# A change to a kernel

A Trainium2 kernel in raw Bass. Each change is traced through the code before it is run; then its result is given, and at the end why.

## The inputs

The reference program's inputs, by name, type and shape:

~~~text
x: float32 [12500, 128]
src: int32 [412500]
dst: int32 [412500]
edge_attr_64: float32 [412500, 64]
L0_gnn_W_in: float32 [128, 128]
L0_gnn_b_in: float32 [128]
L0_gnn_W_out: float32 [128, 128]
L0_gnn_b_out: float32 [128]
L0_gnn_w_ih: float32 [384, 256]
L0_gnn_w_hh: float32 [384, 128]
L0_gnn_b_ih: float32 [384]
L0_gnn_b_hh: float32 [384]
L1_gnn_W1: float32 [320, 128]
L1_gnn_b1: float32 [128]
L1_gnn_W2: float32 [128, 128]
L1_gnn_b2: float32 [128]
L1_gnn_Wa: float32 [64, 1]
L1_gnn_ba: float32 [1]
~~~

## The kernel

This version passes the check below. Parts that the changes do not touch are left out, as marked.

~~~python
import concourse.bass as bass
from concourse import mybir
import numpy as np
F32 = mybir.dt.float32
I32 = mybir.dt.int32
BF16 = mybir.dt.bfloat16
ALU = mybir.AluOpType
ACT = mybir.ActivationFunctionType
AXX = mybir.AxisListType.X
P = 128
N, D, E, BOND = 12500, 128, 412500, 64
NB = -(-N // P)
# ... lines 13 to 15 left out
BK = HU * HV
TP = 125
TT = E // TP
assert TP * TT == E and BK >= NB
RING = 16
# ... lines 21 to 24 left out
assert SLOTS >= (E + NB * (P - 1)) // P
SG = 27
SCOLS = P * SG
assert SCOLS >= SLOTS + RING
HS = SLOTS // 2
SIDE = HS * P
A_TURNS, B_TURNS = 112, 110
S_TURNS = A_TURNS + B_TURNS
assert A_TURNS * RING >= (SIDE + NB * (P - 1)) // P
assert B_TURNS * RING >= (E - SIDE + 2 * NB * (P - 1)) // P
SG_S = A_TURNS * RING // P
S_COLS = 2 * P * SG_S
assert S_COLS >= S_TURNS * RING + RING
QW = 4
QUADROWS = QW * P
QPS = 5
QSTEPS = HS // HALF
QSIDE = QSTEPS // 2 * QPS
assert QSIDE >= (SIDE + NB * (QUADROWS - 1)) // QUADROWS
assert QSIDE >= (E - SIDE + NB * (P - 1) + NB * (QUADROWS - 1)) // QUADROWS
SG_Q = 5
Q_COLS = QSIDE + P * SG_Q
assert P * SG_Q >= QSIDE + QPS
MIX = 16
assert MIX >= HALF + QPS and (QSTEPS + 1) * MIX <= S_COLS
HC, CG = 110, 5
HSTEPS = TT // HC
assert HSTEPS * HC == TT and HSTEPS % 2 == 0 and HC % CG == 0 and CG * HU <= P
PT = 10
PIECES = 3 * D
XW = PIECES // 2
IDS = BOND
XS = IDS + 2
REC = XS + D + 1
WIN = REC - BOND
SRC_NONE, DST_NONE = NB * P, 16000
# ... lines 61 to 66 stand in the diff
CROWS = 110
RINGW = 8800
class Chain:
    def __init__(self, engine, sem):
        self.engine, self.sem, self.base, self.turn, self.per, self.n = engine, sem, 0, 0, 0, 0
    def loop(self, turn, per):
        self.turn, self.per, self.n = turn, per, 0
    def end(self, turns):
        assert self.n == self.per, (self.n, self.per)
        self.base += turns * self.per
        self.turn, self.per, self.n = 0, 0, 0
    def mark(self, instruction):
        instruction.then_inc(self.sem, 1)
        self.n += 1
        if self.per == 0:
            self.base += 1
            self.n = 0
            return self.base
        return self.n
    def wait(self, mark=None):
        if self.per == 0:
            self.engine.wait_ge(self.sem, self.base if mark is None else mark)
        else:
            mark = self.n if mark is None else mark
            self.engine.wait_ge(self.sem, self.turn * self.per + (self.base + mark))
    def link(self, instruction):
        self.mark(instruction)
        self.wait()
class Core:
    def __init__(self, nc, ins, out):
        self.nc, self.ins, self.out = nc, ins, out
        def sb(name, shape, dt=F32):
# ... lines 99 to 101 left out
        self.ident = self.consts[:, P:2 * P]
# ... lines 103 to 106 left out
        self.before = sb("before", [P, P], BF16)
        self.after = sb("after", [P, P], BF16)
        self.ident_b = sb("ident_b", [P, P], BF16)
        self.ones = sb("ones", [P, P], BF16)
        self.ones_f = sb("ones_f", [P, P])
# ... lines 112 to 115 left out
        self.p3_b = self.p3_flat.bitcast(BF16).rearrange("p (b d) -> p b d", d=PIECES)
        self.acc = sb("acc", [P, NB + 1, D + 1])
        self.acc_flat = self.acc[:, :, :].rearrange("p a b -> p (a b)")
        self.ring = sb("ring", [P, RINGW])
# ... lines 120 to 129 left out
        self.sum_out = self.p3_flat[:, 0:(NB + 1) * (D + 1)].rearrange("p (b d) -> p b d", d=D + 1)
        self.spare = self.p3_flat[:, (NB + 1) * (D + 1):(NB + 1) * XW]
        self.bank = [nc.alloc_psum_tensor(f"bank{n}", [P, 512], F32) for n in range(8)]
        self.iota_p = self.bank[7][:, 0:P]
        def dram(name, shape, dt=F32):
            return nc.dram_tensor(name, shape, dt).ap()
# ... lines 136 to 138 left out
        self.x_pad = dram("x_padded", [NPAD, D])
# ... lines 140 to 151 left out
    def part(self, first, words):
        return self.ring[:, first:first + words]
    def sem(self, name):
        self.stage_sems.append(self.nc.alloc_semaphore(name))
        return self.stage_sems[-1]
    def sems(self, name, n):
        return [self.sem(f"{name}{k}") for k in range(n)]
    def weight(self, n, width=D, part=P):
        return self.w[0:part, n * D:n * D + width]
W_IN, W_OUT, W_IH1, W_IH2, W_HH, W_1A, W_1B, W_2, W_1C, W_A = 0, 1, 2, 5, 8, 11, 12, 13, 14, 15
B_IH, B_HH, B_1 = 0, 3, 6
def load_constants_and_count(c):
    nc, ins = c.nc, c.ins
# ... lines 165 to 167 left out
    s_flag, s_cs, s_step, s_viol = c.sem("flag_sum"), c.sem("counts_copied"), c.sem("count_steps"), c.sem("violations")
# ... lines 169 to 173 left out
    after = scratch[:, 7000:7000 + TT // 2].bitcast(BF16)
# ... lines 175 to 189 left out
    with nc.Block() as block:
        @block.sync
        def _(sp):
            sp.dma_start(raw[:, 0, 0:TT], ins["src"].rearrange("(p t) -> p t", p=TP)).then_inc(s_ids, 16)
            sp.dma_start(raw[:, 1, 0:TT], ins["dst"].rearrange("(p t) -> p t", p=TP)).then_inc(s_ids, 16)
            sp.wait_ge(s_fill, 1)
            with nc.allow_non_contiguous_dma(reason="one id per partition"):
                sp.dma_start(raw[0:TP - 1, 1, TT:TT + 1],
                             ins["dst"].rearrange("(p t) -> p t", p=TP)[1:TP, 0:1]).then_inc(s_edge, 16)
            sp.wait_ge(s_pads, 1)
            sp.dma_start(c.ids_d[E:E + P, :], pad_ids).then_inc(s_out, 16)
            for edges in c.edges:
                sp.dma_start(edges[SIDE:SIDE + QUADROWS, :].rearrange("(p k) r -> p k r", k=QW),
                             blank.unsqueeze(1).to_broadcast([P, QW, REC])).then_inc(s_out, 16)
            sp.dma_start(c.bond_d[E:E + P, :], blank_x[:, 0:BOND]).then_inc(s_out, 16)
            sp.dma_start(c.x_pad[N:NPAD, :], blank_x[0:NPAD - N, :]).then_inc(s_out, 16)
# ... lines 206 to 296 left out
def make_slot_tables(c, jobs, label):
    nc = c.nc
    s_in, s_step, s_made, s_out = (c.sem(label + "_counts_in"), c.sem(label + "_steps"), c.sem(label + "_made"),
# ... lines 300 to 304 left out
    upto, zero, rest = c.part(0, BK), c.part(128, BK), c.part(256, BK)
    with nc.Block() as block:
# ... lines 307 to 321 left out
        def _(dve):
            step = Chain(dve, s_step)
            step.link(nc.vector.memset(zero, 0.0))
            for k, (row, slotno, tables, col, limit, shift_by) in enumerate(jobs):
# ... lines 326 to 329 left out
                nodes = c.part(512, sg).bitcast(BF16)[:, 0:sg]
# ... lines 331 to 357 left out
def sort_by_dst(c):
    nc = c.nc
    s_step, s_h, s_rank, s_pos = c.sem("sort_steps"), c.sem("sort_hot"), c.sem("sort_ranks"), c.sem("sort_positions")
    s_run, s_go, s_bond = c.sem("sort_run_in"), c.sem("sort_go"), c.sem("sort_bonds_in")
# ... lines 362 to 439 left out
    s_in, s_hi, s_rem, s_mid, s_low, s_zero = (c.sem("x_in"), c.sem("x_high"), c.sem("x_rest"), c.sem("x_mid"),
                                               c.sem("x_low"), c.sem("x_zero"))
# ... lines 442 to 485 left out
def sum_in_first(c):
    nc = c.nc
    s_tab, s_ready, s_zero, s_step, s_go = (c.sem("p_tables"), c.sem("p_iota"), c.sem("p_zeroed"), c.sem("p_steps"),
                                            c.sem("p_go"))
# ... lines 490 to 493 left out
    PAIRS, BANKS, W = RING // 2, 4, D + 1
    gath = c.part(0, RING * W).rearrange("p (k r) -> p k r", k=RING)
    top = RING * W
# ... lines 497 to 630 left out
def sort_records(c):
    nc = c.nc
    s_tab, s_run, s_first, s_step = c.sem("r_tables"), c.sem("r_run_in"), c.sem("r_first"), c.sem("r_steps")
    s_ids, s_bond, s_sc = c.sems("r_ids_in", RING), c.sems("r_bonds_in", RING), c.sems("r_scattered", RING)
    s_idf, s_hot, s_t, s_tc = c.sem("r_ids_read"), c.sem("r_hot"), c.sem("r_turned"), c.sem("r_turned_copied")
    s_rank, s_read, s_x, s_xv, s_pos, s_go = (c.sem("r_ranks"), c.sem("r_ranks_read"), c.sem("r_x_done"),
                                              c.sem("r_x_copied"), c.sem("r_positions"), c.sem("r_go"))
    QUADS, BK1 = RING // QUAD, NB + 1
    rec = c.part(0, RING * REC).rearrange("p (k r) -> p k r", k=RING)
    top = RING * REC
# ... lines 641 to 659 left out
    turned = [c.bank[1 + n][:, 0:QUAD * P // 2].bitcast(BF16).rearrange("p (k b) -> p k b", k=QUAD) for n in range(2)]
    found = [c.bank[3 + n][:, :].rearrange("p (k d) -> p k d", k=QUAD) for n in range(2)]
    with nc.Block() as block:
# ... lines 663 to 696 left out
        def _(dve):
# ... lines 698 to 719 left out
            def place(i, q):
                g, ks = q // 2, slice(QUAD * q, QUAD * (q + 1))
                dve.wait_ge(s_rank, i * QUADS + (q + 1))
                for j in range(QUAD):
                    nc.vector.tensor_tensor_reduce(
                        junk[:, j, :], ranks[:, j, :], hist[g][:, QUAD * q % HALF + j, :], 1.0, 0.0, ALU.mult, ALU.add,
                        posf[:, q, j:j + 1]).then_inc(s_read, 1)
                for k in range(QUAD * q, QUAD * (q + 1)):
                    dve.wait_ge(s_sc[k], 16 * i)
                dve.wait_ge(s_read, i * RING + QUAD * (q + 1))
                nc.vector.tensor_copy(pos[:, ks], posf[:, q, :]).then_inc(s_pos, 1)
# ... lines 731 to 739 left out
        def _(pe):
# ... lines 741 to 743 left out
            def count(weights, j, q):
                hot_src = hist[q // 2][:, QUAD * q % HALF + j, :]
                return nc.tensor.matmul(ranks[:, j, :], weights[:, :], hot_src, start=False, stop=False,
                                        skip_group_check=True)
# ... lines 748 to 823 left out
def sum_rest(c):
    nc = c.nc
    s_zero, s_step, s_go = c.sem("s_zeroed"), c.sem("s_steps"), c.sem("s_go")
# ... lines 827 to 830 left out
    PAIRS, IN_BANKS, W = RING // 2, 2, D + 1
    GROUPS = ((0, 3), (3, QPS))
    gath = c.part(0, RING * W).rearrange("p (k r) -> p k r", k=RING)
    top = RING * W
# ... lines 835 to 845 left out
    with nc.Block() as block:
        @block.sync
        def _(sp):
            def load_ids(u, g):
                starts = slot_values(c, mybir.EngineType.SP, D_STARTS, u * HALF + HS, HALF)
                sp.wait_ge(s_idx, u + 1)
                for k, start in zip(range(g * HALF, (g + 1) * HALF), starts):
                    sp.dma_start(ids[:, k, :], c.ids_d[bass.ds(start, P), :]).then_inc(s_ids[g], 16)
# ... lines 854 to 872 left out
        def _(dve):
            step = Chain(dve, s_step)
            nc.vector.memset(gath[:, :, D:W], 1.0).then_inc(s_zero, 1)
            nc.vector.memset(c.sum_out, 0.0).then_inc(s_zero, 1)
            dve.wait_ge(s_zero, 2)
            def prepare_in(i, g, ahead=0):
                a, b = g * HALF, (g + 1) * HALF
                dve.wait_ge(s_ids[g], i * (16 * HALF) + 16 * HALF * (ahead + 1))
# ... lines 881 to 883 left out
                step.wait()
                nc.vector.tensor_tensor(hot_in[:, a:b, :], lo_in.unsqueeze(2).to_broadcast([P, HALF, P]),
                                        c.iota_p.unsqueeze(1).to_broadcast([P, HALF, P]), ALU.is_equal).then_inc(s_hot_in, 1)
            def prepare_out(i, g, h, ahead=0):
                a, b = GROUPS[h]
                lo = lo_out[:, a * QW:b * QW]
                dve.wait_ge(s_win[2 * g + h], i * (16 * (b - a)) + 16 * (b - a) * (ahead + 1))
# ... lines 891 to 897 left out
            def add_in(u, r, blocks):
                dve.wait_ge(s_agg_in, u * (PAIRS // 2) + (PAIRS + r + 1))
                for k in range(2 * r, 2 * r + 2):
                    to = c.acc[:, bass.ds(blocks[k], 1), :].rearrange("p o d -> p (o d)")
                    dve.wait_ge(s_acc_in, u * HALF + (k + 2 * IN_BANKS))
                    nc.vector.tensor_tensor(to, in_bank[r % IN_BANKS][:, k % 2 * W:(k % 2 + 1) * W], to,
                                            ALU.add).then_inc(s_acc_in, 1)
            def add_out(u, j, blocks):
                dve.wait_ge(s_agg_out, u * QPS + (2 * QPS + j + 1))
                to = c.sum_out[:, bass.ds(blocks[HALF + j], 1), :].rearrange("p o d -> p (o d)")
                dve.wait_ge(s_acc_out, u * QPS + (j + QPS))
                nc.vector.tensor_tensor(to, out_bank[j], to, ALU.add).then_inc(s_acc_out, 1)
# ... lines 910 to 933 left out
        def _(pool):
            pool.wait_ge(s_zero, 2)
            with pool.Fori(0, HS // RING) as i:
                for g in range(2):
                    pool.wait_ge(s_idx, i * 2 + (g + 3))
                    pool.wait_ge(s_agg_in, i * PAIRS + PAIRS // 2 * (g + 1))
                    pool.sem_inc(s_go, 1)
                    for k in range(g * HALF, (g + 1) * HALF):
                        pool.indirect_dma_start(
                            out=gath[:, k, 0:D], out_offset=None, in_=c.ins["x"],
# ... lines 944 to 946 left out
        def _(pe):
            pe.sem_inc(s_idx, 2)
            pe.sem_inc(s_agg_in, PAIRS)
            pe.sem_inc(s_agg_out, 2 * QPS)
            pe.sem_inc(s_acc_in, 2 * IN_BANKS)
            pe.sem_inc(s_acc_out, QPS)
            pe.wait_ge(s_zero, 2)
            def sum_out(u, g, j):
                for h, (a, b) in enumerate(GROUPS):
                    if j == a:
                        pe.wait_ge(s_hot_out, u * 2 + (h + 1))
                pe.wait_ge(s_acc_out, u * QPS + (j + 1))
                for k in range(QW):
                    last = nc.tensor.matmul(out_bank[j], hot_out[:, j * QW + k, :], win[:, g * QPS + j, k, 2:2 + W],
                                            start=(k == 0), stop=(k == QW - 1))
                last.then_inc(s_agg_out, 1)
            def sum_in(i, g, r):
                u = 2 * i + g
                if r == 0:
                    pe.wait_ge(s_hot_in, u + 1)
                pe.wait_ge(s_acc_in, u * HALF + (2 * r + 2))
                for k in range(2 * r, 2 * r + 2):
                    pe.wait_ge(s_g[g * HALF + k], 16 * i + 16)
                    last = nc.tensor.matmul(in_bank[r % IN_BANKS][:, k % 2 * W:(k % 2 + 1) * W], hot_in[:, g * HALF + k, :],
                                            gath[:, g * HALF + k, :], start=True, stop=True)
                last.then_inc(s_agg_in, 1)
            with pe.Fori(0, QSTEPS // 2) as i:
                for g in range(2):
                    u = 2 * i + g
                    sum_out(u, g, 0)
                    sum_in(i, g, 0)
                    sum_out(u, g, 1)
                    sum_out(u, g, 2)
                    sum_in(i, g, 1)
                    sum_out(u, g, 3)
                    sum_in(i, g, 2)
                    sum_out(u, g, 4)
                    sum_in(i, g, 3)
# ... lines 985 to 1037 stand in the diff
            step = Chain(dve, s_step)
# ... lines 1039 to 1130 stand in the diff
            nc.tensor.matmul(c.bank[2][:, 0:3 * D], col_in, c.weight(W_IH1, 3 * D), start=True, stop=False,
                             skip_group_check=True)
            nc.tensor.matmul(c.bank[2][:, 0:3 * D], col_out, c.weight(W_IH2, 3 * D), start=False, stop=False,
                             skip_group_check=True)
            nc.tensor.matmul(c.bank[2][:, 0:2 * D], third, row(B_HH, 2 * D), start=False, stop=False,
                             skip_group_check=True)
# ... lines 1137 to 1218 stand in the diff
                for n in range(2):
                    b = 2 * i + n
# ... lines 1221 to 1227 stand in the diff
                pool.wait_ge(s_hout[n], 8 * NB)
                pool.wait_ge(s_qout[n], 8 * NB)
def messages(c):
    nc = c.nc
    s_zero, s_step, s_go = c.sem("m_zeroed"), c.sem("m_steps"), c.sem("m_go")
    s_ld, s_g = c.sems("m_loaded", RING), c.sems("m_gathered", RING)
    s_idx, s_hot, s_t, s_tc, s_x = c.sem("m_index"), c.sem("m_onehot"), c.sem("m_transposed"), c.sem("m_t_copied"), c.sem("m_pre_done")
    s_pre, s_w, s_msg, s_agg, s_acc = c.sem("m_pre_added"), c.sem("m_weights"), c.sem("m_msg"), c.sem("m_sum_done"), c.sem("m_added")
    EW = BOND + 2
    top = RING * EW
    edge = c.part(0, top).rearrange("p (k r) -> p k r", k=RING)
    gath = c.part(top, RING * (D + 1)).rearrange("p (k d) -> p k d", d=D + 1)
    top += RING * (D + 1)
    msg = c.part(top, RING * (D + 1)).rearrange("p (k d) -> p k d", d=D + 1)
    top += RING * (D + 1)
    onehot = c.part(top, RING * P).rearrange("p (k d) -> p k d", d=P)
    top += RING * P
    hot_t = [c.part(top + n * (QUAD * P // 2), QUAD * P // 2).bitcast(BF16) for n in range(2)]
    top += QUAD * P
    bond_t = [c.part(top + n * QUAD * P, QUAD * P)[0:BOND, :] for n in range(2)]
    assert top + 2 * QUAD * P <= RINGW
    lo = [c.small[:, 16 + 8 * g:24 + 8 * g] for g in range(2)]
    gidx = [c.small[:, 64 + 8 * g:72 + 8 * g].bitcast(I32) for g in range(2)]
    t_bank, b_bank, x_bank, sums = c.bank[0:2], c.bank[2:4], c.bank[4:6], c.bank[6:8]
    PAIRS, QUADS = RING // 2, RING // QUAD
    with nc.Block() as block:
        @block.sync
        def _(sp):
            for edges, first, last in ((c.edges[0], 0, A_TURNS), (c.edges[1], A_TURNS, S_TURNS + 1)):
                with sp.Fori(first, last) as i:
                    for g in range(2):
                        starts = slot_values(c, mybir.EngineType.SP, S_STARTS, i * RING + g * HALF, HALF)
                        for k, start in zip(range(g * HALF, (g + 1) * HALF), starts):
                            if k % QUAD == 0:
                                sp.wait_ge(s_t, i * QUADS + (k // QUAD + 1))
                            sp.dma_start(edge[:, k, :], edges[bass.ds(start, P), 0:EW]).then_inc(s_ld[k], 16)
        def find(dve, step, i, g):
# ... lines 1265 to 1268 left out
            step.link(nc.vector.tensor_tensor(lo[g], edge[:, a:b, IDS], c.blk_s[:, bass.ds(i * RING + a, HALF)],
                                              ALU.subtract))
# ... lines 1271 to 1275 left out
        def _(dve):
            step = Chain(dve, s_step)
            nc.vector.memset(c.acc[:, :, :], 0.0).then_inc(s_zero, 1)
            nc.vector.memset(gath[:, :, D:D + 1], 0.0).then_inc(s_zero, 1)
            nc.vector.memset(c.p3[:, NB, :], 0.0).then_inc(s_zero, 1)
            dve.wait_ge(s_zero, 3)
# ... lines 1282 to 1285 left out
            def add_gathered(i, q):
# ... lines 1287 to 1289 left out
                for h in range(2):
                    rows = gath[:, QUAD * q + 2 * h:QUAD * q + 2 * h + 2, :]
                    x = x_bank[h][:, 0:2 * (D + 1)].rearrange("p (k d) -> p k d", k=2)
                    nc.vector.tensor_tensor(rows[:, :, 0:D], x[:, :, 0:D], rows[:, :, 0:D], ALU.add).then_inc(s_pre, 1)
                    nc.vector.tensor_copy(rows[:, :, D], x[:, :, D]).then_inc(s_pre, 1)
            add_gathered(0, 0)
            with dve.Fori(0, S_TURNS) as i:
                step.loop(i, 2)
                def add_sums(q):
                    for r in range(2 * q, 2 * q + 2):
                        dve.wait_ge(s_agg, i * PAIRS + (r + 1))
                        for j in range(2):
                            k = 2 * r + j
                            dst = c.acc[:, bass.ds(blocks[k % HALF], 1), :].rearrange("p o d -> p (o d)")
                            nc.vector.tensor_tensor(dst, sums[r % 2][:, j * (D + 1):(j + 1) * (D + 1)], dst,
                                                    ALU.add).then_inc(s_acc, 1)
# ... lines 1306 to 1324 left out
        def _(pool):
            pool.wait_ge(s_zero, 3)
            def gather(i, q):
# ... lines 1328 to 1331 left out
                pool.sem_inc(s_go, 1)
# ... lines 1333 to 1342 left out
        def _(pe):
            pe.sem_inc(s_t, QUADS)
            pe.sem_inc(s_msg, RING)
            pe.sem_inc(s_acc, 4)
            pe.sem_inc(s_pre, 4)
            pe.wait_ge(s_zero, 3)
            def transposes(i, q, first=False):
                pe.wait_ge(s_hot, i * RING + QUAD * (q + 1))
                if not first:
                    pe.wait_ge(s_tc, i * (2 * QUADS) + 2 * (q - 1))
                for j in range(QUAD):
                    pe.wait_ge(s_ld[QUAD * q + j], 16 * i + 16)
                for j in range(QUAD):
                    nc.tensor.transpose(t_bank[q % 2][:, j * P:(j + 1) * P], onehot[:, QUAD * q + j, :], c.ident)
                for j in range(QUAD):
                    last = nc.tensor.transpose(b_bank[q % 2][0:BOND, j * P:(j + 1) * P],
                                               edge[:, QUAD * q + j, 0:BOND], c.ident)
                last.then_inc(s_t, 1)
            def products(i, q):
                blocks = slot_values(c, mybir.EngineType.PE, S_BLOCKS, i * RING + QUAD * q, QUAD)
                pe.wait_ge(s_tc, i * (2 * QUADS) + 2 * (q + 1))
                for j in range(QUAD):
                    if j % 2 == 0:
                        pe.wait_ge(s_pre, i * (4 * QUADS) + (4 * q + j + 2))
                    out = x_bank[j // 2][:, (j % 2) * (D + 1):(j % 2 + 1) * (D + 1)]
                    bond, hot = bond_t[q % 2][:, j * P:(j + 1) * P], hot_t[q % 2][:, j * P:(j + 1) * P]
                    nc.tensor.matmul(out, bond, c.weight(W_1C, D + 1, BOND), start=True, stop=False,
                                     skip_group_check=True)
                    p = c.p3_b[:, bass.ds(blocks[j], 1), :].rearrange("p o d -> p (o d)")
                    nc.tensor.matmul(out[:, 0:D], hot, p[:, 0:D], start=False, stop=False, skip_group_check=True)
                    nc.tensor.matmul(out[:, 0:D], hot, p[:, D:2 * D], start=False, stop=False,
                                     skip_group_check=True)
                    last = nc.tensor.matmul(out[:, 0:D], hot,
p[:, 2 * D:3 * D],
                                            start=False, stop=True, skip_group_check=True)
                last.then_inc(s_x, 1)
# ... lines 1379 to 1397 left out
        def _(act):
# ... lines 1399 to 1406 left out
            with act.Fori(0, S_TURNS) as i:
                def message(q):
# ... lines 1409 to 1411 left out
                    nc.scalar.activation(weights, gath[:, QUAD * q:QUAD * (q + 1), D], ACT.Sigmoid,
                                         bias=c.ba[:, :]).then_inc(s_w, 1)
                    act.wait_ge(s_w, i * QUADS + (q + 1))
                    for j in range(QUAD):
                        k = QUAD * q + j
                        nc.scalar.activation(msg[:, k, 0:D], gath[:, k, 0:D], ACT.Relu,
                                             scale=msg[:, k, D:D + 1]).then_inc(s_msg, 1)
# ... lines 1419 to 1421 left out
def finish(c):
    nc = c.nc
    s_go = c.sem("go5")
    s_step, s_in, s_t, s_tc, s_y2, s_y, s_var, s_std = (c.sem("f_steps"), c.sems("f_in", 2), c.sem("f_t"), c.sem("f_tc"),
                                                       c.sem("f_prod"), c.sem("f_y"), c.sem("f_var"), c.sem("f_std"))
    s_sum = c.sem("f_sums")
    msg, o = c.part(2064, RING * (D + 1)).rearrange("p (k d) -> p k d", d=D + 1), c.part(4128, 2048)
    nodes = c.p3[:, :, 0:D]
    sums = [msg[:, 6 + n, 0:D] for n in range(2)]
# ... lines 1431 to 1433 left out
    t1 = msg[:, 5, 0:D]
    turned, product = c.bank[0:2], c.bank[2:4]
    mv = o[:, 0:2 * NB].rearrange("p (b k) -> p b k", k=2)
    rstd = o[:, 256:256 + NB]
    st, st2 = o[:, 400:406], o[:, 416:418]
# ... lines 1439 to 1455 left out
            def transpose(b, n):
                pe.wait_ge(s_sum, b + 1)
                pe.wait_ge(s_tc, b + 1)
                nc.tensor.transpose(turned[n][:, 0:P], sums[n], c.ident).then_inc(s_t, 1)
# ... lines 1460 to 1519 left out
def kernel(x, src, dst, edge_attr_64, L0_gnn_W_in, L0_gnn_b_in, L0_gnn_W_out, L0_gnn_b_out, L0_gnn_w_ih,
# ... lines 1521 to 1539 left out
    given, ins = {}, {}
    for name, array in arrays.items():
        given[f"in_{name}"] = np.ascontiguousarray(array)
        ins[name] = nc.dram_tensor(f"in_{name}", array.shape, mybir.dt.from_np(array.dtype), kind="ExternalInput").ap()
# ... lines 1544 to 1546 left out
~~~

## The check

Each version is built for the chip and then run in the instruction-level simulator with its race detector on. The run must end, and the outputs must be finite and agree with the reference within bounds. A version can fail by a data race, a semaphore race, a deadlock, NaN or inf, wrong values, a read of memory that it has not written, or a refusal by the build. The simulator fills memory that was never written with NaN and refuses most reads of bytes that still belong to an earlier tile.

## Change 1, to the kernel above

~~~diff
--- before.py
+++ after.py
@@ -61,6 +61,8 @@
 COPIES = 5
 SPARTS = 4
 assert TURNS % SPARTS == 0
+XSLOTS = 7
+assert NB % (2 * XSLOTS) == 0
 XPARTS = 7
 XB = NB // XPARTS
 assert XB * XPARTS == NB
@@ -985,53 +987,70 @@
 def node_update(c):
     nc, ins = c.nc, c.ins
     s_go, s_tab = c.sem("go3"), c.sem("n_tables")
-    s_in, s_step, s_m, s_t, s_tc = c.sems("n_in", 2), c.sem("n_steps"), c.sem("n_means"), c.sem("n_transposed"), c.sem("n_copied")
+    s_in, s_step, s_t, s_tc = c.sems("n_in", XSLOTS), c.sem("n_steps"), c.sem("n_transposed"), c.sem("n_copied")
     s_zero, s_col, s_fold, s_folded = c.sem("n_zeroed"), c.sem("n_bias_in"), c.sem("n_folds"), c.sem("n_folds_copied")
+    s_bias, s_biases, s_rc, s_mean = c.sem("n_bias_pieces"), c.sem("n_bias_rows"), c.sem("n_counts"), c.sem("n_means")
     s_gate, s_sig, s_pre, s_tanh = c.sem("n_gates"), c.sem("n_sig"), c.sem("n_pre"), c.sem("n_tanh")
     s_y, s_var, s_std, s_h, s_ht, s_htc = c.sem("n_y"), c.sem("n_var"), c.sem("n_std"), c.sem("n_h"), c.sem("n_ht"), c.sem("n_htc")
-    s_pq, s_pc, s_qc, s_hout, s_qout = c.sem("n_pq"), c.sem("n_p_copied"), c.sem("n_q_copied"), c.sems("n_h_out", 2), c.sems("n_q_out", 2)
-    s_split = c.sem("n_split")
-    g, m, o = c.part(0, 2064), c.part(2064, RING * (D + 1)), c.part(4128, 2048)
-    msg = m.rearrange("p (k d) -> p k d", d=D + 1)
+    s_pq, s_high, s_q, s_rem, s_mid, s_low = (c.sem("n_pq"), c.sem("n_p_high"), c.sem("n_q_copied"), c.sem("n_p_rest"),
+                                              c.sem("n_p_mid"), c.sem("n_p_low"))
+    s_hout, s_qout = c.sems("n_h_out", 2), c.sems("n_q_out", 2)
     W = D + 1
-    node_sum = c.sum_out
+    top = [0]
+    def place(words, part=P, dt=F32):
+        top[0] += words
+        return c.part(top[0] - words, words)[0:part, :].bitcast(dt)
+    xs = [place(D) for _ in range(XSLOTS)]
+    m_in, m_out = ([place(D) for _ in range(2)] for _ in range(2))
+    m_t = [place(3 * P) for _ in range(2)]
+    has_t = [place(P // 2, 9, BF16) for _ in range(2)]
+    rz = [place(2 * D) for _ in range(2)]
+    t1, t2, t3, keep, drop = (place(D) for _ in range(5))
+    col_in, col_out = place(D), place(D)
+    third = place(P, 1)
+    bias, rest = place(4 * D, 3), place(4 * D, 3)
+    rows9 = place(2 * D, 9, BF16)
+    piece = [place(2 * D, 3, BF16) for _ in range(2)]
+    b1_rest, b1_rows = place(D, 1), place(D // 2, 3, BF16)
+    b1_piece = [place(D // 2, 1, BF16) for _ in range(2)]
+    has = place((NB + 1) * 9 // 2 + 1, P, BF16)[:, 0:(NB + 1) * 9].rearrange("p (b c k) -> p b c k", c=3, k=3)
+    rc_in, rc_out = place(NB + 1), place(NB + 1)
+    mv = place(2 * (NB + 1)).rearrange("p (b k) -> p b k", k=2)
+    rstd = place(NB + 1)
+    st, st2 = place(6), place(2)
+    h1, hT, q, rem = ([place(D) for _ in range(2)] for _ in range(4))
+    assert top[0] <= RINGW
     nodes = c.acc[:, :, 0:D]
-    mx = [g[:, 2 * W + 256 * n:2 * W + 256 * (n + 1)] for n in range(2)]
-    m_out = [g[:, 2 * W + 512 + D * n:2 * W + 512 + D * (n + 1)] for n in range(2)]
-    m_t = [g[:, 2 * W + 768 + 4 * P * n:2 * W + 768 + 4 * P * (n + 1)] for n in range(2)]
-    xs = [m[:, D * n:D * (n + 1)] for n in range(2)]
-    rz = [m[:, 2 * D * (n + 1):2 * D * (n + 2)] for n in range(2)]
-    t1, t2, t3, col_in, col_out = (m[:, D * n:D * (n + 1)] for n in range(6, 11))
-    mv = o[:, 0:2 * (NB + 1)].rearrange("p (b k) -> p b k", k=2)
-    rstd = o[:, 256:256 + NB + 1]
-    st, st2 = o[:, 400:406], o[:, 416:418]
-    rcs = [o[:, 424 + 2 * n:426 + 2 * n] for n in range(2)]
-    h1 = [msg[:, n, 0:D] for n in range(2)]
-    hT = [msg[:, 2 + n, 0:D] for n in range(2)]
-    bias, third = o[:, 512:1024], o[0:1, 1024:1024 + P]
-    q = [msg[:, 4 + n, 0:D] for n in range(2)]
-    pf, rem = msg[:, 10, 0:D], msg[:, 11, 0:D]
-    gates, cand = c.bank[2:4], c.bank[4:6]
-    one = c.ones_f[0:1, 0:P]
+    turned, gates, cand = c.bank[0:2], c.bank[2:4], c.bank[4:6]
     row = lambda n, width=D: c.rows[0:1, n * D:n * D + width]
+    flat = lambda ap: ap.rearrange("p o d -> p (o d)")
+    TURN, TURNS_N = 2 * XSLOTS, NB // (2 * XSLOTS)
     with nc.Block() as block:
         @block.sync
         def _(sp):
+            sp.wait_ge(s_zero, 4)
+            with nc.allow_non_contiguous_dma(reason="one value per partition"):
+                sp.dma_start(col_in[:, 0:1], ins["b_in"]).then_inc(s_col, 16)
+                sp.dma_start(col_out[:, 1:2], ins["b_out"]).then_inc(s_col, 16)
+            for n in range(XSLOTS):
+                sp.dma_start(xs[n], c.x_pad[n * P:(n + 1) * P, :]).then_inc(s_in[n], 16)
             sp.dma_start(c.tab[S_STARTS:S_STARTS + 1, :], c.s_tables[0]).then_inc(s_tab, 16)
             sp.dma_start(c.tab[S_BLOCKS:S_BLOCKS + 1, :], c.s_tables[1]).then_inc(s_tab, 16)
             sp.dma_start(c.blk_s[:, :], c.s_tables[2].to_broadcast([P, S_COLS])).then_inc(s_tab, 16)
-            sp.wait_ge(s_zero, 6)
-            with nc.allow_non_contiguous_dma(reason="one value per partition"):
-                sp.dma_start(col_in[:, 0:1], ins["b_in"]).then_inc(s_col, 16)
-                sp.dma_start(col_out[:, 1:2], ins["b_out"]).then_inc(s_col, 16)
-            def load(b, n):
+            for k, at in ((1, 0), (2, 1), (3, 2)):
+                sp.wait_ge(s_bias, 2 * k)
+                source, b1_source = ((piece[0], b1_piece[0]), (piece[1], b1_piece[1]), (piece[0], b1_piece[0]))[at]
+                sp.dma_start(rows9[3 * at:3 * at + 3, :], source).then_inc(s_biases, 16)
+                sp.dma_start(b1_rows[at:at + 1, :], b1_source).then_inc(s_biases, 16)
+            def reload(i, j):
+                b = i * TURN + j
                 sp.wait_ge(s_y, b + 1)
-                sp.dma_start(xs[n], c.x_pad[bass.ds(b * P, P), :]).then_inc(s_in[n], 16)
-            with sp.Fori(0, NB // 2) as i:
-                for n in range(2):
-                    load(2 * i + n, n)
-            sp.wait_ge(s_y, NB + 1)
-            sp.dma_start(xs[0], c.x_pad[0:P, :]).then_inc(s_in[0], 16)
+                sp.dma_start(xs[j % XSLOTS], c.x_pad[bass.ds((b + XSLOTS) * P, P), :]).then_inc(s_in[j % XSLOTS], 16)
+            with sp.Fori(0, TURNS_N - 1) as i:
+                for j in range(TURN):
+                    reload(i, j)
+            for j in range(XSLOTS):
+                reload(TURNS_N - 1, j)
             sp.wait_ge(s_tab, 48)
         @block.vector
         def _(dve):
@@ -1039,92 +1058,91 @@
             nc.vector.memset(col_in, 0.0).then_inc(s_zero, 1)
             nc.vector.memset(col_out, 0.0).then_inc(s_zero, 1)
             nc.vector.memset(third, 0.0).then_inc(s_zero, 1)
-            for n in range(2):
-                nc.vector.memset(mx[n], 0.0).then_inc(s_zero, 1)
+            dve.wait_ge(s_zero, 3)
+            nc.vector.memset(third[:, 2:3], 1.0).then_inc(s_zero, 1)
+            nc.vector.memset(has, 1.0).then_inc(s_zero, 1)
+            step.mark(nc.vector.tensor_scalar(rc_in, c.acc[:, :, D], 1.0, None, ALU.max))
+            step.mark(nc.vector.tensor_scalar(rc_out, c.sum_out[:, :, D], 1.0, None, ALU.max))
             dve.wait_ge(s_zero, 5)
-            nc.vector.memset(third[:, 2:3], 1.0).then_inc(s_zero, 1)
-            for n in range(2):
-                nc.vector.memset(mx[n][:, D + 2:D + 3], 1.0).then_inc(s_zero, 1)
-            dve.wait_ge(s_zero, 8)
+            for k, sums in enumerate((c.acc, c.sum_out)):
+                nc.vector.tensor_scalar(has[:, :, :, k], sums[:, :, D:W].to_broadcast([P, NB + 1, 3]), 1.0, None,
+                                        ALU.min).then_inc(s_rc, 1)
+            step.wait()
+            nc.vector.reciprocal(rc_in, rc_in).then_inc(s_rc, 1)
+            nc.vector.reciprocal(rc_out, rc_out).then_inc(s_rc, 1)
             dve.wait_ge(s_fold, 1)
             nc.vector.tensor_copy(c.weight(W_IH1, 3 * D), c.bank[0][:, 0:3 * D]).then_inc(s_folded, 1)
             nc.vector.tensor_copy(c.weight(W_IH2, 3 * D), c.bank[1][:, 0:3 * D]).then_inc(s_folded, 1)
-            nc.vector.tensor_copy(bias[:, 0:3 * D], c.bank[2][:, 0:3 * D]).then_inc(s_folded, 1)
-            nc.vector.tensor_copy(bias[:, 3 * D:4 * D], c.bank[3][:, 0:D]).then_inc(s_folded, 1)
-            def means(b, n, turn):
-                into = c.acc[:, bass.ds(b, 1), :].rearrange("p o d -> p (o d)")
-                out = node_sum[:, bass.ds(b, 1), :].rearrange("p o d -> p (o d)")
-                rc = rcs[n]
-                dve.wait_ge(s_in[n], 16 * turn + 16)
-                dve.wait_ge(s_t, b + 1)
+            step.mark(nc.vector.tensor_copy(bias[:, 0:3 * D], c.bank[2][0:3, 0:3 * D]))
+            step.link(nc.vector.tensor_copy(bias[:, 3 * D:4 * D], c.bank[3][0:3, 0:D]))
+            nc.vector.tensor_copy(piece[0], bias).then_inc(s_bias, 1)
+            nc.vector.tensor_copy(b1_piece[0], row(B_1)).then_inc(s_bias, 1)
+            dve.wait_ge(s_bias, 2)
+            step.mark(nc.vector.tensor_tensor(rest, bias, piece[0], ALU.subtract))
+            step.link(nc.vector.tensor_tensor(b1_rest, row(B_1), b1_piece[0], ALU.subtract))
+            nc.vector.tensor_copy(piece[1], rest).then_inc(s_bias, 1)
+            nc.vector.tensor_copy(b1_piece[1], b1_rest).then_inc(s_bias, 1)
+            dve.wait_ge(s_bias, 4)
+            dve.wait_ge(s_biases, 32)
+            nc.vector.tensor_tensor(piece[0], rest, piece[1], ALU.subtract).then_inc(s_bias, 1)
+            nc.vector.tensor_tensor(b1_piece[0], b1_rest, b1_piece[1], ALU.subtract).then_inc(s_bias, 1)
+            def gru(i, j):
+                n, b, x = j % 2, i * TURN + j, xs[j % XSLOTS]
+                y = flat(nodes[:, bass.ds(b, 1), :])
+                dve.wait_ge(s_sig, b + 1)
+                step.link(nc.vector.tensor_tensor(t1, cand[n][:, 0:D], rz[n][:, 0:D], ALU.mult))
+                nc.vector.tensor_tensor(t2, gates[n][:, 2 * D:3 * D], t1, ALU.add).then_inc(s_pre, 1)
+                step.mark(nc.vector.scalar_tensor_tensor(keep, rz[n][:, D:2 * D], 1.0, x, ALU.add, ALU.mult))
+                dve.wait_ge(s_tanh, b + 1)
+                step.link(nc.vector.scalar_tensor_tensor(drop, rz[n][:, D:2 * D], 1.0, t3, ALU.subtract, ALU.mult))
+                nc.vector.tensor_tensor(y, keep, drop, ALU.subtract).then_inc(s_y, 1)
+                dve.wait_ge(s_y, b + 1)
                 dve.sem_inc(s_go, 1)
-                step.mark(nc.vector.tensor_scalar(rc[:, 0:1], into[:, D:D + 1], 1.0, None, ALU.max))
-                step.link(nc.vector.tensor_scalar(rc[:, 1:2], out[:, D:D + 1], 1.0, None, ALU.max))
-                step.link(nc.vector.reciprocal(rc, rc))
-                nc.vector.tensor_scalar(mx[n][:, 0:W], into, rc[:, 0:1], None, ALU.mult).then_inc(s_m, 1)
-                nc.vector.tensor_scalar(m_out[n], out[:, 0:D], rc[:, 1:2], None, ALU.mult).then_inc(s_m, 1)
-                nc.vector.tensor_scalar(mx[n][:, W:W + 1], out[:, D:D + 1], rc[:, 1:2], None, ALU.mult).then_inc(s_m, 1)
-            means(0, 0, 0)
-            with dve.Fori(0, NB // 2) as i:
-                step.loop(i, 18)
-                for n in range(2):
-                    b = 2 * i + n
-                    means(b + 1, 1 - n, i + n)
-                    x = xs[n]
-                    y = nodes[:, bass.ds(b, 1), :].rearrange("p o d -> p (o d)")
-                    dve.wait_ge(s_sig, b + 1)
-                    step.link(nc.vector.tensor_tensor(t1, cand[n][:, 0:D], rz[n][:, 0:D], ALU.mult))
-                    nc.vector.tensor_tensor(t2, gates[n][:, 2 * D:3 * D], t1, ALU.add).then_inc(s_pre, 1)
-                    dve.wait_ge(s_tanh, b + 1)
-                    step.link(nc.vector.tensor_tensor(t1, x, t3, ALU.subtract))
-                    step.link(nc.vector.tensor_tensor(t1, t1, rz[n][:, D:2 * D], ALU.mult))
-                    step.link(nc.vector.tensor_tensor(t1, t1, t3, ALU.add))
-                    nc.vector.tensor_tensor(y, x, t1, ALU.add).then_inc(s_y, 1)
-                    dve.wait_ge(s_y, b + 3)
-                    dve.sem_inc(s_go, 1)
-                    step.link(nc.vector.bn_stats(st, y))
-                    dve.sem_inc(s_go, 1)
-                    step.link(nc.vector.bn_aggr(st2, st))
-                    nc.vector.tensor_copy(mv[:, bass.ds(b, 1), :].rearrange("p o k -> p (o k)"), st2).then_inc(s_var, 1)
-                    dve.wait_ge(s_var, b + 1)
-            step.end(NB // 2)
-            dve.wait_ge(s_t, NB + 3)
+                step.link(nc.vector.bn_stats(st, y))
+                dve.sem_inc(s_go, 1)
+                step.link(nc.vector.bn_aggr(st2, st))
+                nc.vector.tensor_copy(flat(mv[:, bass.ds(b, 1), :]), st2).then_inc(s_var, 1)
+            with dve.Fori(0, TURNS_N - 1) as i:
+                step.loop(i, 5 * TURN)
+                for j in range(TURN):
+                    gru(i, j)
+            step.end(TURNS_N - 1)
+            for j in range(TURN):
+                gru(TURNS_N - 1, j)
+            dve.wait_ge(s_var, NB)
             nc.vector.memset(mv[:, NB, :], 0.0).then_inc(s_var, 1)
             dve.wait_ge(s_var, NB + 1)
             nc.vector.tensor_scalar(rstd, mv[:, :, 1], 1e-5, None, ALU.add).then_inc(s_var, 1)
             dve.wait_ge(s_std, 1)
             step.link(nc.vector.reciprocal(rstd, rstd))
             def normalise(b, n, turn):
-                y = nodes[:, bass.ds(b, 1), :].rearrange("p o d -> p (o d)")
                 if not isinstance(turn, int):
                     dve.wait_ge(s_hout[n], 16 * turn)
-                dve.wait_ge(s_ht, b + 1)
-                dve.sem_inc(s_go, 1)
-                nc.vector.tensor_scalar(h1[n], y, mv[:, bass.ds(b, 1), 0], rstd[:, bass.ds(b, 1)],
-                                        ALU.subtract, ALU.mult).then_inc(s_h, 1)
-            normalise(0, 0, 0)
-            with dve.Fori(0, NB // 2) as i:
-                step.loop(i, 6)
+                    dve.wait_ge(s_ht, b - 1)
+                nc.vector.tensor_scalar(h1[n], flat(nodes[:, bass.ds(b, 1), :]), mv[:, bass.ds(b, 1), 0],
+                                        rstd[:, bass.ds(b, 1)], ALU.subtract, ALU.mult).then_inc(s_h, 1)
+            def split(b, n):
+                parts = flat(c.p3_b[:, bass.ds(b, 1), :])
+                dve.wait_ge(s_high, b + 1)
+                nc.vector.tensor_tensor(rem[n], c.bank[2 + n][:, 0:D], parts[:, 0:D], ALU.subtract).then_inc(s_rem, 1)
+            def lowest(b, n):
+                parts = flat(c.p3_b[:, bass.ds(b, 1), :])
+                dve.wait_ge(s_mid, b + 1)
+                nc.vector.tensor_tensor(parts[:, 2 * D:3 * D], rem[n], parts[:, D:2 * D], ALU.subtract).then_inc(s_low, 1)
+            for n in range(2):
+                normalise(n, n, 0)
+            with dve.Fori(0, NB // 2 - 1) as i:
                 for n in range(2):
-                    b = 2 * i + n
-                    normalise(b + 1, 1 - n, i + n)
-                    dve.wait_ge(s_qout[n], 16 * i)
-                    dve.wait_ge(s_pq, b + 3)
-                    dve.wait_ge(s_pc, b + 3)
-                    nc.vector.tensor_copy(q[n], c.bank[2 + n][:, D:2 * D]).then_inc(s_qc, 1)
-                    parts = c.p3_b[:, bass.ds(b, 1), :].rearrange("p o d -> p (o d)")
-                    step.link(nc.vector.tensor_copy(parts[:, 0:D], pf))
-                    step.link(nc.vector.tensor_tensor(rem, pf, parts[:, 0:D], ALU.subtract))
-                    step.link(nc.vector.tensor_copy(parts[:, D:2 * D], rem))
-                    nc.vector.tensor_tensor(parts[:, 2 * D:3 * D], rem, parts[:, D:2 * D], ALU.subtract).then_inc(s_split, 1)
-                    dve.wait_ge(s_split, b + 1)
-            step.end(NB // 2)
+                    split(2 * i + n, n)
+                    normalise(2 * i + (n + 2), n, i + 1)
+                    lowest(2 * i + n, n)
+            for n in range(2):
+                split(NB - 2 + n, n)
+                lowest(NB - 2 + n, n)
+            dve.wait_ge(s_low, NB)
         @block.tensor
         def _(pe):
-            pe.sem_inc(s_m, 6)
-            for ring in (s_t, s_tc, s_gate, s_pre, s_y):
-                pe.sem_inc(ring, 2)
-            pe.wait_ge(s_zero, 8)
+            pe.wait_ge(s_zero, 4)
             pe.wait_ge(s_col, 32)
             nc.tensor.matmul(c.bank[0][:, 0:3 * D], c.weight(W_IN), c.weight(W_IH1, 3 * D), start=True, stop=True)
             nc.tensor.matmul(c.bank[1][:, 0:3 * D], c.weight(W_OUT), c.weight(W_IH2, 3 * D), start=True, stop=True)
@@ -1137,82 +1155,134 @@
             nc.tensor.matmul(c.bank[2][:, 0:3 * D], third, row(B_IH, 3 * D), start=False, stop=True,
                              skip_group_check=True)
             nc.tensor.matmul(c.bank[3][:, 0:D], third, row(B_HH + 2), start=True, stop=True).then_inc(s_fold, 1)
-            def transposes(b, n):
-                pe.wait_ge(s_m, 3 * b + (3 + 6))
-                pe.wait_ge(s_tc, b + 1)
-                nc.tensor.transpose(c.bank[n][:, 0:P], mx[n][:, 0:D], c.ident)
-                nc.tensor.transpose(c.bank[n][:, P:2 * P], m_out[n], c.ident)
-                nc.tensor.transpose(c.bank[n][:, 2 * P:3 * P], mx[n][:, D:2 * D], c.ident)
-                nc.tensor.transpose(c.bank[n][:, 3 * P:4 * P], xs[n], c.ident).then_inc(s_t, 1)
-            pe.wait_ge(s_folded, 4)
+            def transposes(i, j):
+                n, b = j % 2, i * TURN + j
+                pe.wait_ge(s_mean, 2 * b + 2)
+                pe.wait_ge(s_in[j % XSLOTS], i * 32 + 16 * (j // XSLOTS + 1))
+                pe.wait_ge(s_tc, 2 * b + 2)
+                nc.tensor.transpose(turned[n][:, 0:P], m_in[n], c.ident)
+                nc.tensor.transpose(turned[n][:, P:2 * P], m_out[n], c.ident)
+                nc.tensor.transpose(turned[n][:, 2 * P:3 * P], xs[j % XSLOTS], c.ident)
+                nc.tensor.transpose(turned[n][0:9, 3 * P:3 * P + P // 2].bitcast(BF16),
+                                    has[:, bass.ds(b, 1), :, :].rearrange("p o c k -> p (o c k)"),
+                                    c.ident_b[:, :]).then_inc(s_t, 1)
+            pe.sem_inc(s_tc, 4)
+            pe.sem_inc(s_pre, 2)
+            pe.wait_ge(s_folded, 2)
+            pe.wait_ge(s_bias, 2)
+            pe.wait_ge(s_rc, 4)
             transposes(0, 0)
-            with pe.Fori(0, NB // 2) as i:
-                for n in range(2):
-                    b = 2 * i + n
-                    pe.wait_ge(s_pre, b + 1)
-                    pe.wait_ge(s_tc, b + 3)
-                    in_t, out_t, has_t, x_t = (m_t[n][:, k * P:(k + 1) * P] for k in range(4))
-                    nc.tensor.matmul(gates[n][:, 0:3 * D], in_t, c.weight(W_IH1, 3 * D), start=True, stop=False,
-                                     skip_group_check=True)
-                    nc.tensor.matmul(gates[n][:, 0:3 * D], out_t, c.weight(W_IH2, 3 * D), start=False, stop=False,
-                                     skip_group_check=True)
-                    nc.tensor.matmul(gates[n][:, 0:2 * D], x_t, c.weight(W_HH, 2 * D), start=False, stop=False,
-                                     skip_group_check=True)
-                    nc.tensor.matmul(gates[n][:, 0:3 * D], has_t, bias[:, 0:3 * D], start=False, stop=True,
-                                     skip_group_check=True)
-                    nc.tensor.matmul(cand[n][:, 0:D], x_t, c.weight(W_HH + 2), start=True, stop=False)
-                    nc.tensor.matmul(cand[n][:, 0:D], has_t, bias[:, 3 * D:4 * D], start=False, stop=True).then_inc(s_gate, 1)
-                    transposes(b + 1, 1 - n)
-            pe.wait_ge(s_tc, NB + 3)
-            for ring in (s_ht, s_htc, s_pq, s_pc, s_qc):
-                pe.sem_inc(ring, 2)
+            pe.wait_ge(s_biases, 96)
+            def gate(i, j):
+                n, b = j % 2, i * TURN + j
+                pe.wait_ge(s_pre, b + 1)
+                pe.wait_ge(s_tc, 2 * b + 6)
+                in_t, out_t, x_t = (m_t[n][:, k * P:(k + 1) * P] for k in range(3))
+                nc.tensor.matmul(gates[n][:, 0:3 * D], in_t, c.weight(W_IH1, 3 * D), start=True, stop=False,
+                                 skip_group_check=True)
+                nc.tensor.matmul(gates[n][:, 0:3 * D], out_t, c.weight(W_IH2, 3 * D), start=False, stop=False,
+                                 skip_group_check=True)
+                nc.tensor.matmul(gates[n][:, 0:2 * D], x_t, c.weight(W_HH, 2 * D), start=False, stop=False,
+                                 skip_group_check=True)
+                nc.tensor.matmul(gates[n][:, 0:3 * D], has_t[n], rows9[:, 0:3 * D], start=False, stop=True,
+                                 skip_group_check=True)
+                nc.tensor.matmul(cand[n][:, 0:D], x_t, c.weight(W_HH + 2), start=True, stop=False)
+                nc.tensor.matmul(cand[n][:, 0:D], has_t[n], rows9[:, 3 * D:4 * D], start=False,
+                                 stop=True).then_inc(s_gate, 1)
+            with pe.Fori(0, TURNS_N - 1) as i:
+                for j in range(TURN):
+                    transposes(i + (j + 1) // TURN, (j + 1) % TURN)
+                    gate(i, j)
+            for j in range(TURN):
+                if j + 1 < TURN:
+                    transposes(TURNS_N - 1, j + 1)
+                gate(TURNS_N - 1, j)
+            pe.sem_inc(s_htc, 2)
             def transpose(b, n):
                 pe.wait_ge(s_h, b + 1)
                 pe.wait_ge(s_htc, b + 1)
-                nc.tensor.transpose(c.bank[n][:, 0:P], h1[n], c.ident).then_inc(s_ht, 1)
+                nc.tensor.transpose(turned[n][:, 0:P], h1[n], c.ident).then_inc(s_ht, 1)
+            def products(b, n):
+                pe.wait_ge(s_htc, b + 3)
+                if not isinstance(b, int) or b > 1:
+                    pe.wait_ge(s_rem, b - 1)
+                    pe.wait_ge(s_q, b - 1)
+                nc.tensor.matmul(c.bank[2 + n][:, 0:2 * D], hT[n], c.weight(W_1A, 2 * D), start=True, stop=False,
+                                 skip_group_check=True)
+                nc.tensor.matmul(c.bank[2 + n][:, 0:D], c.ones[0:3, :], b1_rows, start=False, stop=True,
+                                 skip_group_check=True).then_inc(s_pq, 1)
             transpose(0, 0)
-            with pe.Fori(0, NB // 2) as i:
+            for n in range(2):
+                transpose(n + 1, 1 - n)
+                products(n, n)
+            with pe.Fori(1, NB // 2 - 1) as i:
                 for n in range(2):
-                    b = 2 * i + n
-                    pq = c.bank[2 + n]
-                    pe.wait_ge(s_qc, b + 1)
-                    pe.wait_ge(s_pc, b + 1)
-                    pe.wait_ge(s_htc, b + 3)
-                    nc.tensor.matmul(pq[:, 0:D], hT[n], c.weight(W_1A), start=True, stop=False)
-                    nc.tensor.matmul(pq[:, 0:D], one, row(B_1), start=False, stop=True)
-                    nc.tensor.matmul(pq[:, D:2 * D], hT[n], c.weight(W_1B), start=True, stop=True).then_inc(s_pq, 1)
-                    transpose(b + 1, 1 - n)
+                    transpose(2 * i + (n + 1), 1 - n)
+                    products(2 * i + n, n)
+            transpose(NB - 1, 1)
+            for n in range(2):
+                products(NB - 2 + n, n)
         @block.scalar
         def _(act):
+            def scale(b, n):
+                act.wait_ge(s_t, b + 1)
+                for to, sums, rc in ((m_in[n], c.acc, rc_in), (m_out[n], c.sum_out, rc_out)):
+                    nc.scalar.activation(to, flat(sums[:, bass.ds(b, 1), 0:D]), ACT.Copy,
+                                         scale=rc[:, bass.ds(b, 1)]).then_inc(s_mean, 1)
             def copy(b, n):
+                act.wait_ge(s_t, b + 3)
                 act.wait_ge(s_gate, b + 1)
-                act.wait_ge(s_t, b + 3)
-                nc.scalar.copy(m_t[n], c.bank[n][:, 0:4 * P]).then_inc(s_tc, 1)
+                nc.scalar.copy(m_t[n], turned[n][:, 0:3 * P]).then_inc(s_tc, 1)
+                nc.scalar.copy(has_t[n], turned[n][0:9, 3 * P:3 * P + P // 2].bitcast(BF16)).then_inc(s_tc, 1)
+            act.sem_inc(s_t, 2)
+            act.sem_inc(s_gate, 2)
+            act.wait_ge(s_rc, 4)
+            for n in range(2):
+                scale(n, n)
             copy(0, 0)
-            with act.Fori(0, NB // 2) as i:
-                for n in range(2):
-                    b = 2 * i + n
-                    act.wait_ge(s_gate, b + 3)
-                    act.wait_ge(s_y, b + 1)
-                    nc.scalar.activation(rz[n], gates[n][:, 0:2 * D], ACT.Sigmoid).then_inc(s_sig, 1)
+            def gate(i, j, ahead):
+                n, b = j % 2, i * TURN + j
+                if ahead > 0:
                     copy(b + 1, 1 - n)
-                    act.wait_ge(s_pre, b + 3)
-                    act.wait_ge(s_y, b + 2)
-                    nc.scalar.activation(t3, t2, ACT.Tanh).then_inc(s_tanh, 1)
+                if ahead > 1:
+                    scale(b + 2, n)
+                act.wait_ge(s_gate, b + 3)
+                nc.scalar.activation(rz[n], gates[n][:, 0:2 * D], ACT.Sigmoid).then_inc(s_sig, 1)
+                act.wait_ge(s_pre, b + 3)
+                nc.scalar.activation(t3, t2, ACT.Tanh).then_inc(s_tanh, 1)
+            with act.Fori(0, TURNS_N - 1) as i:
+                for j in range(TURN):
+                    gate(i, j, 2)
+            for j in range(TURN):
+                gate(TURNS_N - 1, j, TURN - 1 - j)
             act.wait_ge(s_var, NB + 2)
             nc.scalar.activation(rstd, rstd, ACT.Sqrt).then_inc(s_std, 1)
             def copy_h(b, n):
+                act.wait_ge(s_ht, b + 1)
+                if not isinstance(b, int) or b > 1:
+                    act.wait_ge(s_pq, b - 1)
+                nc.scalar.copy(hT[n], turned[n][:, 0:P]).then_inc(s_htc, 1)
+            def pieces(i, n):
+                b = 2 * i + n
+                parts = flat(c.p3_b[:, bass.ds(b, 1), :])
                 act.wait_ge(s_pq, b + 1)
-                act.wait_ge(s_ht, b + 3)
-                nc.scalar.copy(hT[n], c.bank[n][:, 0:P]).then_inc(s_htc, 1)
+                nc.scalar.copy(parts[:, 0:D], c.bank[2 + n][:, 0:D]).then_inc(s_high, 1)
+                if not isinstance(i, int) or i:
+                    act.wait_ge(s_qout[n], 16 * i)
+                nc.scalar.copy(q[n], c.bank[2 + n][:, D:2 * D]).then_inc(s_q, 1)
+                act.wait_ge(s_rem, b + 1)
+                nc.scalar.copy(parts[:, D:2 * D], rem[n]).then_inc(s_mid, 1)
             copy_h(0, 0)
-            with act.Fori(0, NB // 2) as i:
+            for n in range(2):
+                copy_h(n + 1, 1 - n)
+                pieces(0, n)
+            with act.Fori(1, NB // 2 - 1) as i:
                 for n in range(2):
-                    b = 2 * i + n
-                    act.wait_ge(s_pq, b + 3)
-                    act.wait_ge(s_split, b)
-                    nc.scalar.copy(pf, c.bank[2 + n][:, 0:D]).then_inc(s_pc, 1)
-                    copy_h(b + 1, 1 - n)
+                    copy_h(2 * i + (n + 1), 1 - n)
+                    pieces(i, n)
+            copy_h(NB - 1, 1)
+            for n in range(2):
+                pieces(NB // 2 - 1, n)
         @block.gpsimd
         def _(pool):
             with pool.Fori(0, NB // 2) as i:
@@ -1221,7 +1291,7 @@
                     pool.wait_ge(s_h, b + 1)
                     pool.sem_inc(s_go, 1)
                     pool.dma_start(c.h_dram[bass.ds(b * P, P), :], h1[n]).then_inc(s_hout[n], 16)
-                    pool.wait_ge(s_qc, b + 3)
+                    pool.wait_ge(s_q, b + 1)
                     pool.sem_inc(s_go, 1)
                     pool.dma_start(c.q_dram[bass.ds(b * P, P), :], q[n]).then_inc(s_qout[n], 16)
             for n in range(2):
~~~

### Trace

1. Hunks in order.
 - Constants: `XSLOTS = 7`, with an assert on `NB`.
 - Setup: new semaphores, `place` laying out the ring, the 9-row bf16 bias scheme `has`/`rows9`/`has_t`.
 - sync: loads first, three rounds of bias DMAs on `s_biases`, `reload` through seven `xs` slots.
 - vector: counts, bias pieces, `gru`, `normalise`, `split`, `lowest`.
 - tensor: `transposes`, `gate`, `transpose`, `products` on banks 0 to 5.
 - scalar: `scale`, `copy`, `gate`, `copy_h`, `pieces`.
 - gpsimd: waits on `s_q`.

2. Space and shapes. NB = 98, TURN = 14, TURNS_N = 7; 98 % 14 = 0. `place` reaches 3456 words after `drop`, 5952 after `b1_piece`, 6398 after `has` (446 words), 6901 after `st2`, and 7925 at the end, against RINGW 8800. `has` needs 99*9 = 891 bf16 of 892. It fits.

3. Does the 9-row product mean the same bias? `has[:, :, :, k]` holds in/out flags for k = 0, 1 and 1.0 for k = 2, for each c. `rows9[3 * at:3 * at + 3, :]` holds piece `at` of rows 0 to 2 of banks 2 and 3. Column 0 of `col_in`, column 1 of `col_out` and column 2 of `third` put the three biases in those rows. Index 3c+k matches. Operands are bf16 with K = 9 from partition 0. The transpose output is bf16, 128 elements from byte 1536, an even, aligned run, so the pairwise transpose write in the Trainium skill's PSUM page does no damage.

4. `s_zero`: three memsets, wait 3, then `third[:, 2:3]` makes 4 and `has` 5, all from one in-order engine. sync and tensor wait for 4, which covers the columns and `third`. `s_rc` totals 4 before `scale` and `transposes` use the counts.

5. Fold: `transposes(0, 0)` writes bank 0 after `s_folded` 2; `gate` writes banks 2 and 3 after `s_bias` 2, which follows the `step.link` that waits out both bias copies. Ordered.

6. Bias rounds. sync runs `sp.wait_ge(s_bias, 2 * k)` and then two DMAs, each `.then_inc(s_biases, 16)`. Round 0 goes out at `s_bias` 2 and reads `piece[0]` and `b1_piece[0]`. Round 1 goes out at `s_bias` 4, with no wait on round 0's completion. vector does `dve.wait_ge(s_bias, 4)`, `dve.wait_ge(s_biases, 32)`, then overwrites `piece[0]` and `b1_piece[0]`.
 Question: does 32 mean that round 0 landed? At `s_bias` 4 sync is free to issue round 1 while vector stands at the wait for 32. Four DMAs, 64 increments in all, can then be in flight on one semaphore. 16 from round 0's `rows9` copy plus 16 from round 1's give 32 with round 0's `b1_rows` copy unfinished; likewise the reverse, with `piece[0]` unread.
 Could the queue order close it? The Trainium skill's DMA page says completion is not FIFO per issuing engine and that two DMAs sharing a semaphore can fill each other's count; it asks for one semaphore per in-flight slot. No printed line makes round 1 depend on round 0. The wait can be met by different increments. The subtract into `piece[0]` is then also unordered with round 0's read. tensor's `pe.wait_ge(s_biases, 96)` is the full total and is sound.

7. x slots: block b = 14i + j uses slot j % 7, load number 2i + j//7 + 1; `i * 32 + 16 * (j // XSLOTS + 1)` agrees. `reload` waits `s_y` b+1, after `keep` read x. The last reload is b = 90, loading block 97. One load per semaphore is in flight, unlike step 6.

8. GRU counts. `s_tc` is primed with 4: `transposes(b)` at 2b+2 means copies through b-2, and `gate` at 2b+6 means through b. `s_mean` 2b+2 covers both means of b. `scale` at `s_t` b+1, primed 2, means transposes through b-2. `copy` waits `s_t` b+3 and `s_gate` b+1, so `m_t[n]` is free.
 - b = 0: scales 0 and 1, transpose 0, copy 0, transpose 1 (`s_tc` 4), gate 0 (`s_tc` 6, `s_pre` 1) all proceed.
 - b = 50: `gate` needs `s_pre` 51 = 2 + 49, met by blocks 0 to 48.
 - Last trip: `gate(TURNS_N - 1, j, TURN - 1 - j)` stops the copies after block 97. No cycle.

9. `step.loop(i, 5 * TURN)`: t1, keep, drop, bn_stats, bn_aggr are five marks. `t3` is rewritten only after pre(b+1), which follows `s_y` b+1. The algebra (1+z)x - (z-1)t3 equals the old x + (x-t3)z + t3. `st2` loses its per-block wait; a later bn_aggr comes after the next block's `step.link` waits, which cover the copy.

10. Second half. `normalise(2i+n+2, n, i+1)` waits `s_hout[n]` 16(i+1) and `s_ht` b-1, so h1[n] of b-2 is sent and transposed. `products` waits `s_htc` b+3 (primed 2) and, from b = 2, `s_rem` and `s_q` b-1. `copy_h` waits `s_pq` b-1. `s_qout[n]` 16i protects `q[n]`. For b = 97 `normalise` runs in vector's loop, and the tail calls supply `transpose`, `copy_h`, `products`, `pieces`, `split` and `lowest`. The p3 pieces overwrite `sum_out` only after scalar's last `scale`.

11. Bank sharing in the second half: after `s_high`, vector's `split` reads `c.bank[2 + n][:, 0:D]` while scalar runs `nc.scalar.copy(q[n], c.bank[2 + n][:, D:2 * D])`. Neither waits for the other: `s_q` is waited on only by tensor and gpsimd. The PSUM page counts a ScalarE read against a VectorE read of one bank and quadrant as a collision, disjoint columns included. This is a second fault on the chip, met much later; whether the check reports read against read is not shown by any line.

12. Weighing. The `s_biases` wait for 32 comes before the first gate, and nothing orders round 1's increments after it; it is a defect of the code on every run, though whether wrong bytes result depends on timing. The bank 2/3 read pair follows far later. The forecast is a semaphore race on `n_bias_rows`, with a reported data race (on `piece[0]` or bank 2) the main alternative.

Verdict before the run: it fails with a semaphore race (chance of passing: 22 in 100).

### Result

The version failed with a semaphore race.

~~~text
SemaphoreRace: DVE (I-6737) waits for semaphore $123 n_bias_rows >= 32, which can be met by SP (I-6521) (incremented it to 16), SP (I-6522) (incremented it to 32) and also by SP (I-6524) (incremented it to 48), SP (I-6525) (incremented it to 64): on hardware the wait may pass after either.
~~~

## Trying a fix

Step 6 found this: DVE's `n_bias_rows >= 32` counts SP (I-6521) and (I-6522), yet (I-6524) and (I-6525) can meet it. Round 1's increments can be ordered after that wait; moving it above the `piece[1]` copies, whose `s_bias` increments release round 1, supplies this.

~~~diff
--- before.py
+++ after.py
@@ -1081,8 +1081,8 @@
             step.mark(nc.vector.tensor_tensor(rest, bias, piece[0], ALU.subtract))
             step.link(nc.vector.tensor_tensor(b1_rest, row(B_1), b1_piece[0], ALU.subtract))
+            dve.wait_ge(s_biases, 32)
             nc.vector.tensor_copy(piece[1], rest).then_inc(s_bias, 1)
             nc.vector.tensor_copy(b1_piece[1], b1_rest).then_inc(s_bias, 1)
             dve.wait_ge(s_bias, 4)
-            dve.wait_ge(s_biases, 32)
             nc.vector.tensor_tensor(piece[0], rest, piece[1], ALU.subtract).then_inc(s_bias, 1)
             nc.vector.tensor_tensor(b1_piece[0], b1_rest, b1_piece[1], ALU.subtract).then_inc(s_bias, 1)
~~~

Round 1 starts at `s_bias` 4, now reachable only after vector has passed 32, so only round 0 can meet that wait. Round 0 needs just `s_bias` 2, so no cycle forms, and tensor's 96 stays the full total. No count or space changes. The remaining risk is a hidden second fault, such as the concurrent reads of banks 2 and 3 from step 11, though two reads are no data race. A pass is likelier than not. Chance of passing: 77 in 100.

The patched version failed with a data race.

~~~text
PsumBankConflict: PSUM bank conflict (core 0): DVE READ(bank2) and the earlier Activation READ(bank2) both use PSUM bank 2, partitions 0-31, and nothing orders them: the earlier instruction is Activation instruction #3120 and engine DVE is only synchronized with Activation instructions through #3119. Two engines may not access one 2048-byte PSUM bank within the same 32-partition quadrant at the same time, reads included and whether or not their bytes overlap (here partitions 0-127 on Activation and 0-127 on DVE): the bank is one single-ported RAM per partition and the hardware does not arbitrate. On trn2 the NEFF runs to completion and NRT reports TRAINIUM_NC_ERROR_TYPE_PSUM_COLLISION (NRT_EXEC_COMPLETED_WITH_ERR, code 1004), a colliding read can return corrupted data and a colliding Activation or DVE write is mostly dropped; measured for every pairing of a PE write, an Activation read or write and a DVE read or write in one block, clean across quadrants and across banks. Order the two with a semaphore wait, or put them on different banks. (neuron-cc's scheduler fences such pairs, in
~~~

### A second try, on top of the first

The first fault is gone: no semaphore race on `n_bias_rows` is reported, and the fault of step 11, which it hid, now shows. The message, cut after "in", has DVE reading bank 2 with Activation ordered only through #3119, while #3120 also reads bank 2. In `pieces`, scalar copies columns 0:D and raises `s_high`, then copies D:2D into `q[n]` and raises `s_q`. `split` waits only for `s_high` at b+1, so its subtract may run beside the second copy; those two copies fit #3119 and #3120. The change set it off by moving the `q` copy from vector to scalar. The repair can order the second copy before the subtract. A wait for `s_q` at b+1 in `split` does so for every block and both banks, and keeps the copy on scalar.

~~~diff
--- before.py
+++ after.py
@@ -1125,4 +1125,5 @@
                 parts = flat(c.p3_b[:, bass.ds(b, 1), :])
                 dve.wait_ge(s_high, b + 1)
+                dve.wait_ge(s_q, b + 1)
                 nc.vector.tensor_tensor(rem[n], c.bank[2 + n][:, 0:D], parts[:, 0:D], ALU.subtract).then_inc(s_rem, 1)
             def lowest(b, n):
~~~

Block b's `q` copy waits only for `s_pq` and an earlier `s_qout[n]`, and scalar asks for `s_rem` b+1 after it, so the new wait closes no cycle. `s_q` rises once a block, and scalar's next read of the bank follows `products`, which waits for `s_rem`. Banks 4 and 5 are read by vector alone and banks 0 and 1 by scalar alone in the loops. A later stage could still hide a fault, but those lines are unchanged. Chance of passing: 87 in 100.

The patched version passed the check.

The run confirms both orders together, the first also by the earlier message; the patched version was not run on a chip. It cures both faults. Round 1 and vector's `piece[1]` copies now wait for round 0, and `split` waits for the `q` copy, which from block 2 on waits for a DMA. A wait in sync before round 1 would spare the copies. The first try's "two reads are no data race" is false: the check fails them as one. The second try names only half of what set off the bank fault: the `q` copy moved to scalar, and vector's subtract now reads the bank itself, where it had read `pf` in SBUF.

## Why change 1 failed

Before the change there were no bias rounds: vector copied `bias` out of banks 2 and 3, and tensor read it as it was. A wait for a count of DMA increments is sound only when each increment it did not count is ordered after the wait, or after the increments it did count. The Trainium skill's DMA page adds that completion is not FIFO per issuing engine and asks for one semaphore per in-flight slot.

The second fault has its own rule, from the skill's PSUM page: two engines may not access one bank and quadrant at the same time, reads and disjoint columns included. Before the change `dve.wait_ge(s_pc, b + 3)` put vector's `q` copy after scalar's `pf` copy, and vector then split `pf` in SBUF.

A chip could be harmed: the subtract into `piece[0]` may overwrite bytes that round 0 has not read, so `rows9` could take wrong bias pieces (not run).

The trace in hindsight. Step 6 decided the first run, and step 11 the second: its pair of unordered reads is what the check reported once the semaphore race was gone, which settles the question that step 11 left open. The counts recomputed in steps 2, 7, 8 and 10 agree with the code, 7925 words and the last reload at block 90 among them.

Step 12 ranked the semaphore race first and named a data race on bank 2 among the alternatives. Both were there, one hidden behind the other. The patched version keeps the change's split of the work and orders the two reads.

To carry over. When successive rounds of DMAs increment one semaphore and an engine waits for an early round's partial total before reusing its source, check whether a later round's increments are ordered after that wait or after the increments it counts; if neither, they can meet the wait. When a copy out of PSUM moves to another engine, or an engine starts to read a bank directly, check that every other engine's access to the same bank and quadrant, reads included, is still ordered with it.
